# A change to a kernel

A Trainium2 kernel in Tile for eight cores. Each change is traced through the code before it is run; then its result is given, and at the end why.

## The inputs

From the reference program:

~~~python
kernel_name = 'mk_conv_seq_d1_conv_nchw256_4bc06a'
_drawn_inputs = setup_float32
def setup_float32(seed: int = 0):
    np.random.seed(seed)
    _w = jnp.asarray
    def _rec_inputs():
        import jax
        import jax.numpy as jnp
        _gk = jax.random.key(0)
        x = 7.22e-05 + 1 * jax.random.normal(jax.random.fold_in(_gk, 1), (32, 256, 32, 32), jnp.float32)
        return x
    x = _rec_inputs()
    def _L0_conv_setup():
        import jax, jax.numpy as jnp
        import numpy as np
        T_FRAME = 8
        BN_EPS = 1e-05
        def _conv1x1(x_flat, w, b):
            return jnp.einsum('oc,ncp->nop', w, x_flat) + b[None, :, None]
        key = jax.random.key(0)
        ks = jax.random.split(key, 9)
        N, C, H, W = (32, 256, 32, 32)
        scale = 1.0 / np.sqrt(C)
        return {'x': jax.random.normal(ks[0], (N, C, H, W), dtype=jnp.float32), 'w1': jax.random.normal(ks[1], (C, C), dtype=jnp.float32) * scale, 'b1': jax.random.normal(ks[2], (C,), dtype=jnp.float32) * 0.01, 'w2': jax.random.normal(ks[3], (C, C), dtype=jnp.float32) * scale, 'b2': jax.random.normal(ks[4], (C,), dtype=jnp.float32) * 0.01, 'w0': jax.random.normal(ks[5], (C, C), dtype=jnp.float32) * scale, 'b0': jax.random.normal(ks[6], (C,), dtype=jnp.float32) * 0.01, 'gamma': jax.random.normal(ks[7], (C,), dtype=jnp.float32) * 0.1 + 1.0, 'beta': jax.random.normal(ks[8], (C,), dtype=jnp.float32) * 0.01}
    _L0_conv_all = _L0_conv_setup()
    _L0_conv_in = {k: v for k, v in _L0_conv_all.items() if k in ('w1', 'b1', 'w2', 'b2', 'w0', 'b0', 'gamma', 'beta', )}
    del _L0_conv_all
    return {
        "x": x,
        "L0_conv_w1": _L0_conv_in["w1"],
        "L0_conv_b1": _L0_conv_in["b1"],
        "L0_conv_w2": _L0_conv_in["w2"],
        "L0_conv_b2": _L0_conv_in["b2"],
        "L0_conv_w0": _L0_conv_in["w0"],
        "L0_conv_b0": _L0_conv_in["b0"],
        "L0_conv_gamma": _L0_conv_in["gamma"],
        "L0_conv_beta": _L0_conv_in["beta"],
    }
def setup_float32(seed=0):
    import zlib
    import numpy as np
    out = dict(_drawn_inputs(seed))
    spreads = {}
    factors = {'L0_conv_b1': 8.0, 'L0_conv_b2': 8.0, 'L0_conv_b0': 8.0, 'L0_conv_beta': 8.0}
    for name, (base, spread) in spreads.items():
        noise = np.random.default_rng([zlib.crc32(name.encode()), seed]).standard_normal(out[name].shape)
        drawn = base * np.exp(spread * noise) if base else spread * noise
        out[name] = jnp.asarray(drawn.astype(out[name].dtype))
    for name, factor in factors.items():
        out[name] = (out[name] * factor).astype(out[name].dtype)
    return out
def setup_inputs():
    return {k: jnp.asarray(v).astype(jnp.bfloat16) for k, v in setup_float32(0).items()}
~~~

## The kernel

This version passes the check below.

~~~python
import contextlib
from concourse import bass, mybir
from concourse.libnrt import PhysicalAddress, logical_to_physical_core_id
from concourse.kernels.custom_comms.operand import get_peer_info
from concourse.masks import make_identity
BF = mybir.dt.bfloat16
F32 = mybir.dt.float32
F32R = mybir.dt.float32r
ET = mybir.EngineType
ACT = mybir.ActivationFunctionType
ALU = mybir.AluOpType
AX = mybir.AxisListType
P = 128
T = 8
NTOT = 32 * 1024
EPS = 1e-5
GROUP = [list(range(8))]
def input_shard_spec():
    return {"x": (("core_a", "core_b"), None, None, None)}
def route(arm, r):
    there = arm.logical - arm.logical % 8 + r
    p = PhysicalAddress.from_phys(
        logical_to_physical_core_id(there, arm.node_id_4, trn_type="TRN2"), node_id=arm.node_id_4)
    return get_peer_info(arm.pa, p)
def kernel(tc, ins, outs):
    nc = tc.nc
    with contextlib.ExitStack() as es:
        es.enter_context(tc.manual_schedule(engines={ET.PE, ET.Activation, ET.DVE, ET.SP}))
        body(tc, nc, ins, outs, es)
def body(tc, nc, ins, outs, es):
    out = outs[0]
    x = ins["x"]
    xv = x.rearrange("f (c p) y z -> f p c (y z)", p=P)
    keep = es.enter_context(tc.sbuf_pool(name="keep", bufs=1))
    ps = es.enter_context(tc.psum_pool(name="ps", bufs=1))
    pr = tc.sbuf_pool(name="pr", bufs=1, side="right")
    prE = pr.__enter__()
    pss = tc.psum_pool(name="pss", bufs=1, side="right")
    psS = pss.__enter__()
    psx = [tc.psum_pool(name="ps0", bufs=1)]
    psx.append(psx[0].__enter__())
    def S_tile(name):
        return psS.tile([P, 2, 512], F32, name=name, tag="S", bufs=2)
    def S3_tile(name):
        return psx[1].tile([P, 2, 512], F32, name=name, tag="S3", bufs=1)
    def u_tile(name, dt=F32, n=512):
        return ps.tile([P, n], dt, name=name, tag="u", bufs=2)
    turn, wide = [-1], [1]
    def c_tile(name, n=512):
        turn[0] += wide[0]
        if turn[0] % 4 < 2:
            return u_tile(name, n=n)
        return psx[1].tile([P, n], F32, name=name, tag="x", bufs=2)
    w1 = keep.tile([P, 2, 256], BF, name="w1")
    w2 = keep.tile([P, 2, 256], BF, name="w2")
    nc.sync.dma_start(out=w2[:], in_=ins["L0_conv_w2"].rearrange("(o p) c -> p o c", p=P))
    pid = nc.sync.partition_id()
    h = pid % 2
    w0 = keep.tile([P, 2, 256], BF, name="w0")
    xin = keep.tile([P, 2, T, 1024], BF, name="xin")
    vb = keep.tile([2, P], BF, name="vb")
    vecs = keep.tile([4, P], BF, name="vecs")
    def load_half(f, other, eng, h):
        start = 512 - h * 512 if other else h * 512
        eng.dma_start(out=xin[:, :, f, other * 512:(other + 1) * 512], in_=xv[f][:, :, bass.ds(start, 512)])
    def load_x(f):
        load_half(f, 0, nc.sync, h)
        load_half(f, 1, nc.sync, h)
    def row(nm):
        return ins[nm].rearrange("(o p) -> o p", p=P)
    nc.scalar.dma_start(out=w1[:], in_=ins["L0_conv_w1"].rearrange("(o p) c -> p o c", p=P))
    load_x(0)
    nc.sync.dma_start(out=w0[:], in_=ins["L0_conv_w0"].rearrange("(o p) c -> p o c", p=P))
    nc.scalar.dma_start(out=vb[:], in_=row("L0_conv_b1"))
    nc.gpsimd.dma_start(out=vecs[0:2, :], in_=row("L0_conv_gamma"))
    nc.gpsimd.dma_start(out=vecs[2:4, :], in_=row("L0_conv_beta"))
    w0T = keep.tile([P, 2, 256], BF, name="w0T")
    ident = keep.tile([P, P], BF, name="ident")
    make_identity(nc, ident[:])
    p1 = tc.sbuf_pool(name="p1", bufs=1)
    p1e = p1.__enter__()
    junk = p1e.tile([P, 512], BF, name="junk")
    nc.vector.memset(junk[:], 0.0)
    warm = S3_tile("warm")
    def warm_pe(n, cols=512):
        for _ in range(n):
            nc.tensor.matmul(warm[:, 0, 0:cols], lhsT=junk[:, 0:P], rhs=junk[:, 0:cols], start=True, stop=True)
    warm_pe(5)
    warm_pe(1, 256)
    z = keep.tile([P, 2, T, 512], BF, name="z")
    stat = keep.tile([P, 2, 2, T], F32, name="stat")
    nc.gpsimd.memset(stat[:], 0.0)
    pkt = [keep.tile([P, 4, 2], F32, name=f"pkt{hf}") for hf in range(2)]
    nmax = keep.tile([P, 28], F32, name="nmax")
    Lsum = keep.tile([P, 28], F32, name="Lsum")
    Rall = keep.tile([P, 28], F32, name="Rall")
    ones = keep.tile([P, 1], BF, name="ones")
    nc.gpsimd.memset(ones[:], 1.0)
    scr = keep.tile([P, 2], F32, name="scr")
    epst = keep.tile([P, 1], F32, name="epst")
    nc.gpsimd.memset(epst[:], EPS)
    load_x(1)
    load_x(2)
    for o in range(2):
        nc.sync.dma_start_transpose(out=w0T[:, :, o * P:(o + 1) * P], in_=w0[:, o, :])
    for f, o in ((3, 0), (3, 1), (4, 0), (5, 0), (6, 0), (7, 0), (4, 1), (5, 1), (6, 1), (7, 1)):
        load_half(f, o, nc.sync, h)
    m_sb = keep.tile([P, 2, 256], BF, name="m_sb")
    r_sb = keep.tile([P, 2], F32, name="r_sb")
    vcol = keep.tile([P, 4], F32, name="vcol")
    b1c = keep.tile([P, 2], BF, name="b1c")
    attn = [(0, 0)] + [(t - 1, t - 2) for t in range(2, T)]
    a_of = [0, 0] + list(range(1, 7))
    qs, ETs, VT = {}, {}, {}
    late = []
    def q_mm1(i, half, kh, bank, t=slice(0, 512)):
        nc.tensor.matmul(bank, lhsT=m_sb[:, kh, half * P:(half + 1) * P], rhs=xin[:, kh, attn[i][0], t],
                         start=kh == 0, stop=kh == 1)
    def q_mm(i, half, bank):
        for kh in range(2):
            q_mm1(i, half, kh, bank)
    def do_q0():
        q_tiles(0)
        ta, tb = slice(0, P), slice(P, 512)
        qa = [u_tile(f"q0a{half}", n=P)[:] for half in range(2)]
        qb = [S3_tile("q0b0")[:, 0, 0:384], S_tile("q0b1")[:, 0, 0:384]]
        q_mm1(0, 0, 0, qa[0], ta)
        q_mm1(0, 0, 0, qb[0], tb)
        q_mm1(0, 1, 0, qa[1], ta)
        q_mm1(0, 0, 1, qa[0], ta)
        q_mm1(0, 1, 1, qa[1], ta)
        q_mm1(0, 1, 0, qb[1], tb)
        q_mm1(0, 0, 1, qb[0], tb)
        q_mm1(0, 1, 1, qb[1], tb)
        for t, q in ((ta, qa), (tb, qb)):
            nc.vector.tensor_scalar(qs[0][:, 0, t], q[0], r_sb[:, 0:1], None, ALU.add)
            nc.scalar.activation(qs[0][:, 1, t], q[1], ACT.Identity, bias=r_sb[:, 1:2])
    def q_tiles(i):
        qs[i] = p1e.tile([P, 2, 512], BF, name=f"q{i}", tag="q", bufs=5)
        ETs[i] = (prE if i else keep).tile([P, 8, 512], BF, name=f"ET{i}")
    def q_half(i, half):
        if half == 0:
            q_tiles(i)
        bank = c_tile(f"qp{i}_{half}")
        q_mm(i, half, bank[:])
        if half:
            nc.scalar.activation(qs[i][:, half, :], bank[:], ACT.Identity, bias=r_sb[:, half:half + 1])
        else:
            nc.vector.tensor_scalar(qs[i][:, half, :], bank[:], r_sb[:, half:half + 1], None, ALU.add)
    def do_q(i, banks, on_act=False):
        q_tiles(i)
        for half in range(2):
            q_mm(i, half, banks[half])
        if on_act:
            nc.scalar.activation(qs[i][:, 0, :], banks[0], ACT.Identity, bias=r_sb[:, 0:1])
        else:
            nc.vector.tensor_scalar(qs[i][:, 0, :], banks[0], r_sb[:, 0:1], None, ALU.add)
        nc.scalar.activation(qs[i][:, 1, :], banks[1], ACT.Identity, bias=r_sb[:, 1:2])
    def flush():
        while late:
            late.pop(0)()
    def do_S(i, tb, tile=S_tile, between=None):
        f2 = attn[i][1]
        sp = tile(f"sp{i}_{tb}")
        k = i * 4 + tb
        for kh in range(2):
            for n in range(2):
                nc.tensor.matmul(sp[:, n, :], lhsT=qs[i][:, kh, tb * P:(tb + 1) * P],
                                 rhs=xin[:, kh, f2, n * 512:(n + 1) * 512], start=kh == 0, stop=kh == 1)
        nc.vector.tensor_reduce(nmax[:, k:k + 1], sp[:], AX.XY, ALU.max, negate=True)
        if between:
            between()
        flush()
        E = prE.tile([P, 1024], BF, name=f"E{i}_{tb}", tag="E", bufs=12)
        nc.scalar.activation(E[:], sp[:].rearrange("p n t -> p (n t)"), ACT.Exp, bias=nmax[:, k:k + 1],
                             accum_out=Lsum[:, k:k + 1])
        def norm():
            nc.vector.reciprocal(Rall[:, k:k + 1], Lsum[:, k:k + 1])
            if k < 26:
                nc.gpsimd.tensor_scalar(E[:], E[:], Rall[:, k:k + 1], 1.0, ALU.mult, ALU.mult)
            else:
                nc.vector.tensor_scalar(E[:], E[:], Rall[:, k:k + 1], None, ALU.mult)
            def transpose():
                nc.sync.dma_start_transpose(out=ETs[i][:, :, tb * P:(tb + 1) * P], in_=E[:])
            if held is None or k < 4:
                transpose()
            else:
                held.append(transpose)
        late.append(norm)
    held = []
    for f in range(T):
        VT[0, f] = (p1e if f < T - 1 else keep).tile([P, 8, P], BF, name=f"VT0_{f}", tag=f"VT0_{f}" if f < T - 1 else "VTl")
    def V_part(hf, f, kh, bank):
        if kh == 0 and hf:
            VT[1, f] = keep.tile([P, 8, P], BF, name=f"VT1_{f}", tag="VTl" if f == T - 1 else "VT1",
                                 bufs=1 if f == T - 1 else 3)
        for j in range(4):
            t = slice((kh * 4 + j) * P, (kh * 4 + j + 1) * P)
            for c in range(2):
                nc.tensor.matmul(bank[:, j * P:(j + 1) * P], lhsT=xin[:, c, f, t],
                                 rhs=w0T[:, c, hf * P:(hf + 1) * P], start=c == 0, stop=c == 1)
        def evac(act=kh == 1):
            dst = VT[hf, f][:, kh * 4:(kh + 1) * 4, :].rearrange("p j o -> p (j o)")
            if act:
                nc.scalar.copy(dst, bank)
            else:
                nc.vector.tensor_copy(dst, bank)
        return evac
    zps = {}
    def z_mm(hf, f, bank, js, t=slice(0, 512)):
        for j in js:
            nc.tensor.matmul(bank, lhsT=VT[hf, f][:, j, :], rhs=ETs[a_of[f]][:, j, t], start=j == 0, stop=j == 7)
    def z_stats(hf, f, bank, t=slice(0, 512), sums=None, later=False):
        s = [stat[:, hf, k, f:f + 1] for k in range(2)] if sums is None else sums
        n = t.stop - t.start
        sq = keep.tile([P, n], BF, name=f"sq{hf}_{f}_{n}", tag=f"sq{n}", bufs=1)
        nc.vector.tensor_scalar(z[:, hf, f, t], bank, 1.0, None, ALU.mult, ALU.add, accum_out=s[0])
        def square():
            return nc.scalar.activation(sq[:], bank, ACT.Square, scale=NTOT ** 0.5, accum_out=s[1])
        return square if later else square()
    rows = [slice(0, 256), slice(256, 384), slice(384, 512)]
    def z_last(hf):
        f, ones = order[hf][-1], []
        for th, t in enumerate(rows):
            bank = c_tile(f"zl{hf}_{th}", n=t.stop - t.start)[:]
            z_mm(hf, f, bank, range(8), t)
            k = [pkt[hf][:, 1 + th, i:i + 1] for i in range(2)]
            sq = keep.tile([P, t.stop - t.start], BF, name=f"sql{hf}_{th}", tag="sql", bufs=2)
            ones.append(nc.scalar.activation(sq[:], bank, ACT.Square, scale=NTOT ** 0.5, accum_out=k[1]))
            nc.vector.tensor_scalar(z[:, hf, f, t], bank, 1.0, None, ALU.mult, ALU.add, accum_out=k[0])
            if th == 0:
                nc.vector.tensor_reduce(pkt[hf][:, 0, 0:1], stat[:, hf, 0], AX.X, ALU.add)
                nc.vector.tensor_reduce(pkt[hf][:, 0, 1:2], stat[:, hf, 1], AX.X, ALU.add)
        return ones[1]
    order = [list(range(T)), [2, 3, 4, 5, 6, 7, 0, 1]]
    first = {}
    def prep_first(hf):
        first[hf] = zg, xb = [keep.tile([P, 3, 512], BF, name=f"{n}{hf}", tag=n, bufs=1) for n in ("zg", "xb")]
        f = order[hf][0]
        eng = nc.vector if hf else nc.gpsimd
        eng.tensor_scalar(zg[:], z[:, hf, f:f + 3, :], vcol[:, hf:hf + 1], 1.0, ALU.mult, ALU.mult)
        eng.tensor_scalar(xb[:], xin[:, hf, f:f + 3, 0:512], vcol[:, 2 + hf:3 + hf], 1.0, ALU.add, ALU.mult)
    vp = u_tile("vp", BF, 1024)
    nc.tensor.transpose(vp[:, 0:2], vb[:], ident[0:2, 0:2])
    nc.vector.tensor_copy(b1c[:], vp[:, 0:2])
    mp = [S_tile(f"mp{mh}") for mh in range(2)]
    for mh in range(2):
        for oh in range(2):
            nc.tensor.matmul(mp[mh][:, 0, 0:256], lhsT=w1[:, oh, mh * P:(mh + 1) * P], rhs=w2[:, oh, :],
                             start=oh == 0, stop=oh == 1)
    nc.vector.tensor_scalar(m_sb[:, 0, :], mp[0][:, 0, 0:256], 1.0 / 16, None, ALU.mult)
    nc.scalar.activation(m_sb[:, 1, :], mp[1][:, 0, 0:256], ACT.Identity, scale=1.0 / 16)
    rp = u_tile("rp")
    for mh in range(2):
        for oh in range(2):
            nc.tensor.matmul(rp[:, mh:mh + 1], lhsT=w2[:, oh, mh * P:(mh + 1) * P], rhs=b1c[:, oh:oh + 1],
                             start=oh == 0, stop=oh == 1)
    nc.vector.tensor_scalar(r_sb[:], rp[:, 0:2], 1.0 / 16, None, ALU.mult)
    do_q0()
    def prep_vecs():
        wp = c_tile("wp")[:].bitcast(BF)
        nc.tensor.transpose(wp[:, 0:4], vecs[:], ident[0:4, 0:4])
        nc.scalar.copy(vcol[:], wp[:, 0:4])
    def give_V(cc, sem, tiles):
        for arm in tc.SwitchCoreId([ET.Pool], n=256):
            i = route(arm, arm.logical % 8 ^ 1)
            for v in tiles:
                cc.remote_dma(v[:, 4:8, :], v[:, 0:4, :], remote_sem=sem, pid=i.peer_pid,
                              routing_id=i.peer_routing_id, dma_engine_mask=i.peer_dma_mask)
            cc.wait_inc(sem, bin(i.peer_dma_mask).count("1") * len(tiles), acquire=[v[:, 4:8, :] for v in tiles])
    def exchange():
        nonlocal held
        tiles = [VT[0, f] for f in range(T)]
        with tc.collective(replica_groups=GROUP, shared_outs=[v[:, 4:8, :] for v in tiles], sems=1, stream=2) as cc:
            give_V(cc, cc.sems[0], tiles)
        for transpose in held:
            transpose()
        held = None
    do_S(0, 0, S_tile)
    def q1():
        flush()
        do_q(1, [u_tile("q1a")[:], u_tile("q1b")[:]])
    do_S(0, 1, S_tile, between=q1)
    do_S(0, 2, S3_tile)
    do_S(0, 3, S_tile)
    do_q(2, [u_tile("q2a")[:], u_tile("q2b")[:]])
    do_S(1, 0, S_tile)
    do_S(1, 1, S3_tile)
    def swap_psx(n, four):
        psx[0].__exit__(None, None, None)
        psx[:] = [tc.psum_pool(name=f"ps{n}", bufs=1)]
        psx.append(psx[0].__enter__())
        turn[0], wide[0] = -1 if four else 0, four
    swap_psx(1, 1)
    def V0(f):
        V_part(0, f, 0, c_tile(f"v0_{f}")[:])(f % 2 == 1)
    def q(i):
        return [lambda: q_half(i, 0), lambda: q_half(i, 1)]
    def z0(f):
        def part(k):
            if k == 0:
                zps[f] = c_tile(f"z0_{f}")[:]
            z_mm(0, f, zps[f], range(2 * k, 2 * k + 2))
            if k == 3:
                z_stats(0, f, zps[f])
        return [lambda k=k: part(k) for k in range(4)]
    work = {6: [lambda: V0(0), lambda: V0(1)], 7: [lambda: V0(2), lambda: V0(3)],
            8: [lambda: V0(4), lambda: V0(5), lambda: V0(6)], 9: [lambda: V0(7)] + q(3), 10: q(4)}
    zs = [z0(f) for f in range(T - 1)]
    zq = q(5) + q(6) + zs[0] + zs[1] + zs[2] + zs[3] + zs[4] + zs[5] + zs[6]
    for u in range(11, 28):
        work[u] = [zq.pop(0) for _ in range(2 if u < 13 or u in (13, 16, 19) else 1)]
    work[12].append(prep_vecs)
    for u in range(6, 28):
        if u == 13:
            swap_psx(2, 0)
        tile = S3_tile if u >= 13 and u % 3 == 2 else S_tile
        first_S = u == 7
        if first_S:
            do_S(u // 4, u % 4, tile)
        for w in work[u]:
            w()
        if not first_S:
            do_S(u // 4, u % 4, tile)
        if u == 9:
            exchange()
    while len(zq) > 8:
        zq.pop(0)()
    flush()
    nc.scalar.activation(scr[:, 0:1], ones[:], ACT.Sqrt)
    swap_psx(3, 1)
    turn[0] = 1
    while zq:
        zq.pop(0)()
    prep_first(0)
    pss.__exit__(None, None, None)
    psy = es.enter_context(tc.psum_pool(name="psy", bufs=1, side="right"))
    def y_tile(name, n=512):
        return psy.tile([P, n], F32, name=name, tag="y", bufs=4)
    p1.__exit__(None, None, None)
    tail = es.enter_context(tc.sbuf_pool(name="tail", bufs=1))
    recv = [tail.tile([P, 8 - 1, T, 512], BF, name="recv0")]
    gath = [keep.tile([P, 32, 2], F32, name=f"gath{hf}") for hf in range(2)]
    def V1(f):
        return [V_part(1, f, kh, y_tile(f"v1_{f}_{kh}")[:]) for kh in range(2)]
    z_last(0)
    for k, f in enumerate(order[1][0:2]):
        V_part(1, f, 0, y_tile(f"v1_{f}_0")[:])(k == 1)
    def z1(f):
        bank = c_tile(f"z1_{f}")[:]
        z_mm(1, f, bank, range(8))
        return lambda later=False: z_stats(1, f, bank, later=later)
    sm = [keep.tile([P, 10], F32, name=f"sm{hf}") for hf in range(2)]
    def chain(hf):
        st, nvar, rstd, a, b, mg, nb = sm[hf][:, 0:2], *(sm[hf][:, 2 + i:3 + i] for i in range(6))
        g, be = vcol[:, hf:hf + 1], vcol[:, 2 + hf:3 + hf]
        zg, xb = first[hf]
        zo = [z[:, hf, f, :] for f in order[hf][0:3]]
        nc.vector.tensor_reduce(st, gath[hf][:].rearrange("p r k -> p k r"), AX.X, ALU.add)
        nc.vector.scalar_tensor_tensor(nvar, st[:, 0:1], st[:, 0:1], st[:, 1:2], ALU.mult, ALU.subtract)
        nc.vector.scalar_tensor_tensor(mg, st[:, 0:1], 1.0 / NTOT, g, ALU.mult, ALU.mult)
        nc.vector.tensor_scalar(nvar, nvar, 0.0, None, ALU.min)
        nc.scalar.activation(rstd, nvar, ACT.Sqrt, scale=-1.0 / (NTOT * NTOT), bias=epst[:])
        for k in range(2):
            nc.vector.tensor_scalar(zg[:, k, :], zg[:, k, :], mg, None, ALU.subtract)
        nc.vector.reciprocal(rstd, rstd)
        nc.scalar.activation(zg[:, 1, :], zg[:, 1, :], ACT.Identity, scale=rstd)
        nc.vector.scalar_tensor_tensor(nb, mg, -1.0, rstd, ALU.mult, ALU.mult)
        nc.vector.scalar_tensor_tensor(zo[0], zg[:, 0, :], rstd, xb[:, 0, :], ALU.mult, ALU.add)
        nc.scalar.activation(zg[:, 2, :], zg[:, 2, :], ACT.Identity, bias=nb, scale=rstd)
        nc.vector.tensor_tensor(a, g, rstd, ALU.mult)
        nc.vector.tensor_tensor(b, nb, be, ALU.add)
        nc.vector.tensor_tensor(zo[1], zg[:, 1, :], xb[:, 1, :], ALU.add)
        f = order[hf][3]
        nc.vector.tensor_scalar(z[:, hf, f, :], z[:, hf, f, :], a, b, ALU.mult, ALU.add)
        nc.vector.tensor_tensor(zo[2], zg[:, 2, :], xb[:, 2, :], ALU.add)
        add_x(hf, f)
        return a, b
    def add_x(hf, f):
        nc.vector.tensor_tensor(z[:, hf, f, :], z[:, hf, f, :], xin[:, hf, f, 0:512], ALU.add)
    def scale_z(hf, f, a, b):
        nc.scalar.activation(z[:, hf, f, :], z[:, hf, f, :], ACT.Identity, bias=b, scale=a)
    ov = out.rearrange("(v t) (h p) y x -> v h p t (y x)", v=4, h=2)
    n_sem = 17
    def broadcast(cc, sems, hf):
        inc = cc.remote_dma_broadcast_einops(gath[hf][:].rearrange("p (r a) k -> p r (a k)", a=4),
                                             pkt[hf][:].rearrange("p a k -> p (a k)"), remote_sem=sems[15],
                                             repeat="R p f -> S p R f")
        cc.wait_inc(sems[15], inc, acquire=[gath[hf][:]])
    pairs = [[slice(o[2 * k], o[2 * k] + 2) for k in range(4)] for o in order]
    def halves(p):
        return [slice(p.start, p.start + 1), slice(p.start + 1, p.stop)]
    def stores(cc, sems, hf, hold=None):
        parts = halves(pairs[hf][0]) + pairs[hf][1:]
        for arm in tc.SwitchCoreId([ET.Pool, ET.SP], n=256):
            r = arm.logical % 8
            if r == 0:
                cc.wait_entry_barrier(synchronizes=[])
                def send(dst, src):
                    return nc.sync.dma_start(out=dst, in_=src)
                def store(s, fs, hf=hf):
                    src = recv[hf][:, s - 1, fs] if s else z[:, hf, fs]
                    return send(ov[s // 2, hf][:, fs, (s % 2) * 512:(s % 2) * 512 + 512], src)
                def store2(s, fs):
                    if hf == 0 and fs is parts[-1]:
                        return
                    if fs.stop - fs.start > 1:
                        store(s, fs)
                        store(s + 1, fs)
                    else:
                        send(ov[s // 2, hf][:, fs.start].rearrange("p (r a) -> p r a", r=2),
                             recv[hf][:, s - 1:s + 1, fs.start])
                own = halves(pairs[hf][0]) + halves(pairs[hf][1])
                if hf:
                    last = pairs[0][-1]
                    for s, fs in [(2, p) for p in halves(last)] + [(s, last) for s in range(3, 8)]:
                        one = store(s, fs, 0)
                        if fs.start == last.start and s == 2:
                            tc.add_manual_dep(one.ins, hold.ins.name, mybir.DependencyInfo(
                                mybir.DependencyClass.Sync, mybir.DependencyReason.DATA), reason="behind the sums")
                        if s > 5:
                            store(0, own.pop(0))
                for fs in own:
                    store(0, fs)
                for k, fs in enumerate(parts):
                    cc.wait_inc(sems[k], 16 * 3, acquire=[recv[hf][:, 0:3, fs]])
                    store(1, fs)
                    store2(2, fs)
                    for s in (4, 6):
                        cc.wait_inc(sems[s // 2 * 5 - 5 + k], 8 * 2, acquire=[recv[hf][:, s - 1:s + 1, fs]])
                        store2(s, fs)
                    if k == 1:
                        store(0, parts[3])
                        store(0, parts[4])
            else:
                i = route(arm, 0)
                for k, fs in enumerate(parts):
                    cc.remote_dma(recv[hf][:, r - 1, fs], z[:, hf, fs], remote_sem=sems[max(r // 2 - 1, 0) * 5 + k],
                                  pid=i.peer_pid, routing_id=i.peer_routing_id, dma_engine_mask=i.peer_dma_mask)
    o1 = order[1]
    with tc.collective(replica_groups=GROUP, shared_outs=[gath[0][:], recv[0][:]] + [VT[1, f][:, 4:8, :] for f in o1[0:2]], sems=2 * n_sem) as cc:
        broadcast(cc, cc.sems[n_sem:], 0)
        give_V(cc, cc.sems[2 * n_sem - 1], [VT[1, f] for f in o1[0:2]])
        v2, s0 = V1(o1[2]), z1(o1[0])
        v2[0](True)
        a, b = chain(0)
        s1, v3 = z1(o1[1]), V1(o1[3])
        for f in range(4, T):
            scale_z(0, f, a, b)
        v2[1](False)
        add_x(0, 4)
        add_x(0, 5)
        s0 = s0(True)
        add_x(0, 6)
        v3[0](False)
        add_x(0, 7)
        s0()
        v3[1]()
        s1()
        stores(cc, cc.sems[n_sem:], 0)
    for k in range(2, T - 2):
        z1(o1[k])()
        for ev in V1(o1[k + 2]):
            ev()
    prep_first(1)
    pr.__exit__(None, None, None)
    tail1 = es.enter_context(tc.sbuf_pool(name="tail1", bufs=1, side="right"))
    recv.append(tail1.tile([P, 8 - 1, T, 512], BF, name="recv1"))
    with tc.collective(replica_groups=GROUP, shared_outs=[gath[1][:]] + [recv[1][:]], sems=n_sem, stream=1) as cc:
        z1(o1[T - 2])()
        hold = z_last(1)
        broadcast(cc, cc.sems, 1)
        a, b = chain(1)
        for f in o1[4:]:
            scale_z(1, f, a, b)
            add_x(1, f)
        stores(cc, cc.sems, 1, hold)
    psx[0].__exit__(None, None, None)
~~~

## The check

Each version is built for the chip and then run in the instruction-level simulator with its race detector on. The run must end, and the outputs must be finite and agree with the reference within bounds. A version can fail by a data race, a semaphore race, a deadlock, NaN or inf, wrong values, a read of memory that it has not written, or a refusal by the build. The simulator fills memory that was never written with NaN and refuses most reads of bytes that still belong to an earlier tile. Tile gives a tile its slot at its first write; tiles of one tag take their slots in the order in which the code first writes them, while other ready work may be reordered; a deadlock over slots is found when the kernel is built.

## Change 1, to the kernel above

~~~diff
--- before.py
+++ after.py
@@ -192,8 +192,10 @@
         VT[0, f] = (p1e if f < T - 1 else keep).tile([P, 8, P], BF, name=f"VT0_{f}", tag=f"VT0_{f}" if f < T - 1 else "VTl")
     def V_part(hf, f, kh, bank):
         if kh == 0 and hf:
-            VT[1, f] = keep.tile([P, 8, P], BF, name=f"VT1_{f}", tag="VTl" if f == T - 1 else "VT1",
-                                 bufs=1 if f == T - 1 else 3)
+            if f < 2:
+                VT[1, f] = keep.tile([P, 8, P], BF, name=f"VT1_{f}")
+            else:
+                VT[1, f] = prE.tile([P, 1024], BF, name=f"VT1_{f}", tag="E", bufs=12)[:].rearrange("p (j o) -> p j o", j=8)
         for j in range(4):
             t = slice((kh * 4 + j) * P, (kh * 4 + j + 1) * P)
             for c in range(2):
@@ -261,13 +263,17 @@
         wp = c_tile("wp")[:].bitcast(BF)
         nc.tensor.transpose(wp[:, 0:4], vecs[:], ident[0:4, 0:4])
         nc.scalar.copy(vcol[:], wp[:, 0:4])
-    def give_V(cc, sem, tiles):
+    def give_V(cc, sem, tiles, wait=True):
         for arm in tc.SwitchCoreId([ET.Pool], n=256):
             i = route(arm, arm.logical % 8 ^ 1)
             for v in tiles:
                 cc.remote_dma(v[:, 4:8, :], v[:, 0:4, :], remote_sem=sem, pid=i.peer_pid,
                               routing_id=i.peer_routing_id, dma_engine_mask=i.peer_dma_mask)
-            cc.wait_inc(sem, bin(i.peer_dma_mask).count("1") * len(tiles), acquire=[v[:, 4:8, :] for v in tiles])
+            if wait:
+                wait_V(cc, sem, tiles, arm)
+    def wait_V(cc, sem, tiles, arm):
+        i = route(arm, arm.logical % 8 ^ 1)
+        cc.wait_inc(sem, bin(i.peer_dma_mask).count("1") * len(tiles), acquire=[v[:, 4:8, :] for v in tiles])
     def exchange():
         nonlocal held
         tiles = [VT[0, f] for f in range(T)]
@@ -344,14 +350,15 @@
     def V1(f):
         return [V_part(1, f, kh, y_tile(f"v1_{f}_{kh}")[:]) for kh in range(2)]
     z_last(0)
-    for k, f in enumerate(order[1][0:2]):
-        V_part(1, f, 0, y_tile(f"v1_{f}_0")[:])(k == 1)
+    own_V = [V_part(1, f, 0, y_tile(f"v1_{f}_0")[:]) for f in order[1][0:4]]
+    own_V[0](False)
+    own_V[1](True)
     def z1(f):
         bank = c_tile(f"z1_{f}")[:]
         z_mm(1, f, bank, range(8))
         return lambda later=False: z_stats(1, f, bank, later=later)
     sm = [keep.tile([P, 10], F32, name=f"sm{hf}") for hf in range(2)]
-    def chain(hf):
+    def chain(hf, between=None):
         st, nvar, rstd, a, b, mg, nb = sm[hf][:, 0:2], *(sm[hf][:, 2 + i:3 + i] for i in range(6))
         g, be = vcol[:, hf:hf + 1], vcol[:, 2 + hf:3 + hf]
         zg, xb = first[hf]
@@ -361,6 +368,8 @@
         nc.vector.scalar_tensor_tensor(mg, st[:, 0:1], 1.0 / NTOT, g, ALU.mult, ALU.mult)
         nc.vector.tensor_scalar(nvar, nvar, 0.0, None, ALU.min)
         nc.scalar.activation(rstd, nvar, ACT.Sqrt, scale=-1.0 / (NTOT * NTOT), bias=epst[:])
+        if between:
+            between()
         for k in range(2):
             nc.vector.tensor_scalar(zg[:, k, :], zg[:, k, :], mg, None, ALU.subtract)
         nc.vector.reciprocal(rstd, rstd)
@@ -390,7 +399,7 @@
     pairs = [[slice(o[2 * k], o[2 * k] + 2) for k in range(4)] for o in order]
     def halves(p):
         return [slice(p.start, p.start + 1), slice(p.start + 1, p.stop)]
-    def stores(cc, sems, hf, hold=None):
+    def stores(cc, sems, hf, hold=None, then=None):
         parts = halves(pairs[hf][0]) + pairs[hf][1:]
         for arm in tc.SwitchCoreId([ET.Pool, ET.SP], n=256):
             r = arm.logical % 8
@@ -411,6 +420,8 @@
                         send(ov[s // 2, hf][:, fs.start].rearrange("p (r a) -> p r a", r=2),
                              recv[hf][:, s - 1:s + 1, fs.start])
                 own = halves(pairs[hf][0]) + halves(pairs[hf][1])
+                if then:
+                    then(arm)
                 if hf:
                     last = pairs[0][-1]
                     for s, fs in [(2, p) for p in halves(last)] + [(s, last) for s in range(3, 8)]:
@@ -437,31 +448,37 @@
                 for k, fs in enumerate(parts):
                     cc.remote_dma(recv[hf][:, r - 1, fs], z[:, hf, fs], remote_sem=sems[max(r // 2 - 1, 0) * 5 + k],
                                   pid=i.peer_pid, routing_id=i.peer_routing_id, dma_engine_mask=i.peer_dma_mask)
+                    if then and k == 1:
+                        then(arm)
     o1 = order[1]
-    with tc.collective(replica_groups=GROUP, shared_outs=[gath[0][:], recv[0][:]] + [VT[1, f][:, 4:8, :] for f in o1[0:2]], sems=2 * n_sem) as cc:
+    with tc.collective(replica_groups=GROUP, shared_outs=[gath[0][:], recv[0][:]] + [VT[1, f][:, 4:8, :] for f in o1[0:4]], sems=2 * n_sem + 1) as cc:
         broadcast(cc, cc.sems[n_sem:], 0)
         give_V(cc, cc.sems[2 * n_sem - 1], [VT[1, f] for f in o1[0:2]])
-        v2, s0 = V1(o1[2]), z1(o1[0])
-        v2[0](True)
-        a, b = chain(0)
-        s1, v3 = z1(o1[1]), V1(o1[3])
+        own_V[2](True)
+        given = [VT[1, f] for f in o1[2:4]]
+        s0 = z1(o1[0])
+        def give_more():
+            own_V[3](True)
+            give_V(cc, cc.sems[2 * n_sem], given, False)
+        a, b = chain(0, give_more)
+        s1, v4 = z1(o1[1]), V1(o1[4])
         for f in range(4, T):
             scale_z(0, f, a, b)
-        v2[1](False)
         add_x(0, 4)
         add_x(0, 5)
         s0 = s0(True)
         add_x(0, 6)
-        v3[0](False)
+        v4[0](False)
         add_x(0, 7)
         s0()
-        v3[1]()
+        v4[1]()
         s1()
-        stores(cc, cc.sems[n_sem:], 0)
+        stores(cc, cc.sems[n_sem:], 0, then=lambda arm: wait_V(cc, cc.sems[2 * n_sem], given, arm))
     for k in range(2, T - 2):
         z1(o1[k])()
-        for ev in V1(o1[k + 2]):
-            ev()
+        if k + 3 < T:
+            for ev in V1(o1[k + 3]):
+                ev()
     prep_first(1)
     pr.__exit__(None, None, None)
     tail1 = es.enter_context(tc.sbuf_pool(name="tail1", bufs=1, side="right"))
~~~

### Trace

1. The diff, hunk by hunk.
   - `V_part`: `VT[1, f]` leaves tags "VT1" (3 bufs) and "VTl". Frames 0 and 1 get own tiles in `keep`; frames 2 to 7 become a view of a `prE` tile, tag "E", 12 bufs.
   - `give_V`/`wait_V`: the wait becomes separable.
   - After `z_last(0)`: four own-half V banks (tag "y") instead of two.
   - `chain`: a `between` call after the Sqrt.
   - `stores`: a `then(arm)` call in both arms.
   - First collective: frames 4 and 5 also come from the peer, semaphore 34 is added, and frame 6 becomes the locally computed one. The later loop computes V three ahead.

2. Shapes of the new V tile. The tile is `[P, 1024]` BF16, 2048 bytes, equal to E. `rearrange("p (j o) -> p j o", j=8)` gives `[P, 8, 128]`. Uses are `[:, kh*4:(kh+1)*4, :]` flattened to 512 columns, `[:, j, :]` as lhsT, and `v[:, 4:8, :]`; all are contiguous within a partition, so the operands stay legal. In `keep`, three slots of 2 KiB become two tiles of 2 KiB, and the E tag does not grow.

3. Do V tiles collide with E tiles? There are 28 E tiles (u = 0..27), so the next first writes are numbers 28 to 33, six tiles over 12 slots. Frames 2, 3, 4, 5, 6, 7 take the slots of E16 to E21. Those were last read by their `dma_start_transpose`, and Tile makes the first write of a slot wait for that release. The transposes were all issued: `held` is `None` after `exchange()`, and the last `flush()` precedes `z_last(0)`. No V tile reuses another V tile's slot.

4. Does a view outlive its pool? `pr.__exit__` follows the loop `for k in range(2, T - 2)`. With `order[1] = [2,3,4,5,6,7,0,1]`, z1 runs on 2 and 3 in the collective, then on 4, 5, 6, 7 for k = 2..5. After the exit only `z1(o1[6])` = frame 0 and `z_last(1)` = frame 1 remain, and those tiles are in `keep`, because `f < 2`. The split matches exactly.

5. Is every V complete before use? Frames 2 and 3: own half from `own_V[0]`, `own_V[1]`, other half from the first `give_V`. Frames 4 and 5: own half from `own_V[2]`, `own_V[3]`, other half from `given`. Frame 6: `V1(o1[4])` writes both halves. Loop: k=2 builds o1[5]=7, k=3 builds 0, k=4 builds 1, and k=5 gives k+3=8, skipped. Frame 7 is read at k=5 and built at k=2. All eight are covered.

6. Is the received half the right one? `load_half` puts a core's own 512 tokens in columns 0:512 and the peer's in 512:1024, with `h = pid % 2`. The peer is `arm.logical % 8 ^ 1`; its kh=0 part is this core's tokens 512:1024, landing in blocks 4 to 7. `ETs` uses that same order, since S is made from the same `xin`. Values agree.

7. PSUM banks. `own_V` opens v1_2_0, v1_3_0, v1_4_0, v1_5_0: four tiles of tag "y", `bufs=4`. The next y tiles, v1_6_0 and v1_6_1, reuse the banks of frames 2 and 3, evacuated by `own_V[0](False)` and `own_V[1](True)`, both written earlier. Does an engine wait backwards? PE runs the four V groups, z1(2), z1(3), V1(6). z1(2) needs the first exchange; V1(6) needs only those two evacuations. Neither is behind PE work that follows it. ACT runs `own_V[2]`, the Sqrt, then `own_V[3]`; the banks were filled before z1. No cycle. Later y tiles take the other two banks after `own_V[2]` and `own_V[3]`.

8. Semaphores. `sems=2*n_sem + 1` = 35. The store semaphores are 17..31 (index at most 10+4=14 in the slice), the broadcast is 17+15=32, the first gift 33, the new gift `cc.sems[34]`. No index is shared. Each `remote_dma` adds the popcount of its mask, two are sent, and `wait_V` waits for popcount times `len(tiles)` = 2. Only the peer increments it, so no partial count of another transfer can satisfy it.

9. Does every core wait? On r = 0 `then(arm)` runs before the stores; on r = 1..7 the line `if then and k == 1` runs it once, among five parts. The call with hf = 1 passes no `then`. Each core waits once.

10. Can the split wait hang? Core A's Pool waits in `stores` for peer B's sends in `give_more`. B's sends need B's evacuations of frames 4 and 5 and the first collective's entry; B reaches them ahead of its own `stores`. Those evacuations hang on the broadcast chain and not on A's `stores`. Core 0's later `recv` waits need other cores' sends, which need only their own pair's gift. The dependency is acyclic.

11. May the peer write blocks 4 to 7 too early? They are in `shared_outs`, so readiness covers them, as it covers `recv[0]`, also unwritten beforehand. For frames 4 and 5 this listing precedes `own_V[2](True)`; the local evacuation writes blocks 0:4 only, disjoint bytes. The slot belonged to E18 or E19, whose readers must finish before the slot is given.

12. May PE read frame 4 or 5 before arrival? `acquire=[v[:, 4:8, :] ...]` marks the written bytes in both arms, and `z1(o1[2])`, `z1(o1[3])` are traced after `stores`. The first z1 of the loop therefore carries that dependency. The Trainium skill's page "DMA: Bandwidth & Descriptors" says only the full completion count means all data landed, and the wait takes the full count.

13. Can a send still be reading `v[:, 0:4]` when `recv1` overlays `prE`? The send is recorded as a reader of the tile in its collective, and the pool exit and `recv[1]`'s entry in the next `shared_outs` come after. How the library closes a send is not printed; nothing printed removes that access.

14. The Sqrt neighbours: `between()` is placed after ACT has issued rstd and before DVE touches `zg`; it changes neither. `own_V[3](True)` writes V only.

15. Weighing. No fault was found. The riskiest new access is PE's read of blocks 4 to 7 of frames 4 and 5; `wait_V` with its `acquire`, run in every arm, closes it. The remaining doubt is the unprinted release of sent tiles and any limit on semaphores. The forecast is a pass.

Verdict before the run: it passes the check (chance of passing: 80 in 100).

### Result

The version passed the check.

## Why change 1 passed

A near version failed with a semaphore race:

~~~text
concourse.bass_interp.WorkerRaceCondition: Worker process crashed during simulation: 1 (exit code 1), 5 (exit code 1), 8 (exit code 1)
Worker 1 raised bass_rust.SemaphoreRace: DVE (I-26112) waits for semaphore $134 collective_33_88 >= 16, which can be met by core 7 (I-3177) (incremented it to 2), core 1 (I-3177) (incremented it to 4), core 2 (I-3177) (incremented it to 6), core 5 (I-3177) (incremented it to 8), core 1 (I-3975) (incremented it to 24) and also by core 1 (I-3975) (incremented it to 24), core 6 (I-3177) (incremented it to 26), core 0 (I-3177) (incremented it to 28): on hardware the wait may pass after either.
[cut]
~~~

From that version to this one:

~~~diff
--- before.py
+++ after.py
@@ -452,5 +452,5 @@
                         then(arm)
     o1 = order[1]
-    with tc.collective(replica_groups=GROUP, shared_outs=[gath[0][:], recv[0][:]] + [VT[1, f][:, 4:8, :] for f in o1[0:4]], sems=2 * n_sem) as cc:
+    with tc.collective(replica_groups=GROUP, shared_outs=[gath[0][:], recv[0][:]] + [VT[1, f][:, 4:8, :] for f in o1[0:4]], sems=2 * n_sem + 1) as cc:
         broadcast(cc, cc.sems[n_sem:], 0)
         give_V(cc, cc.sems[2 * n_sem - 1], [VT[1, f] for f in o1[0:2]])
@@ -460,5 +460,5 @@
         def give_more():
             own_V[3](True)
-            give_V(cc, cc.sems[2 * n_sem - 2], given, False)
+            give_V(cc, cc.sems[2 * n_sem], given, False)
         a, b = chain(0, give_more)
         s1, v4 = z1(o1[1]), V1(o1[4])
@@ -474,5 +474,5 @@
         v4[1]()
         s1()
-        stores(cc, cc.sems[n_sem:], 0, then=lambda arm: wait_V(cc, cc.sems[2 * n_sem - 2], given, arm))
+        stores(cc, cc.sems[n_sem:], 0, then=lambda arm: wait_V(cc, cc.sems[2 * n_sem], given, arm))
     for k in range(2, T - 2):
         z1(o1[k])()
~~~

The place most easily broken is the semaphore of the new gift. `give_V(cc, cc.sems[2 * n_sem], given, False)` and `wait_V(cc, cc.sems[2 * n_sem], given, arm)` use index 34, which exists because `sems=2 * n_sem + 1` allots 35. The stores use 17 to 31. The broadcast gets `cc.sems[n_sem:]` and takes `sems[15]`, index 17 + 15 = 32. The first gift uses 33. So within this collective the new count shares its slot with nothing.

The near version used `2 * n_sem - 2`, which is 32, the broadcast's own slot. Its message shows this: a DVE wait for `>= 16` could be met by increments of 2 from several cores together with core 1's `I-3975`, which lifts the count from 8 to 24. A step of 2 is the broadcast's push, 8 × 2 = 16 in all; the step of 16 is one gift DMA, since the near version puts nothing else on slot 32. The wait could pass with `gath[0]` incomplete.

The rule behind the message: a wait that different increments can meet may pass after either, when an increment that it did not count is ordered neither after the wait nor after the increments that it counted. The skill page on DMA gives the same arithmetic for two DMAs sharing one semaphore. The three places that differ between the versions all concern this slot.

Arrival is guarded by `acquire=[v[:, 4:8, :] for v in tiles]`, declared in both arms of `stores`, so the later z matmuls on frames 4 and 5 wait for the full count. Behaviour on a chip: not run.

The trace in hindsight. The forecast was right, and step 8 decided it: the recount gives stores 17 to 31, broadcast 32, first gift 33, new gift 34 of 35.

Step 10 is false in "Core A's Pool waits in `stores` for peer B's sends": by default `cc.wait_inc` executes nothing and holds no engine; later accesses to the acquired bytes wait. Step 9's "Each core waits once" is false likewise: each core declares the count once. Step 10 also errs in "which need only their own pair's gift": the sends into `recv` carry normalised `z`, which needs the sums of all eight cores, and they do not wait for the new gift to arrive. Of the two evacuations it ties to the broadcast chain, only frame 5's follows the Sqrt; `own_V[2](True)` comes before the chain. Step 12's account, through `acquire`, is the right one, so the verdict stands.

Steps 13 and 15 rested on the unprinted closing of sends. The simulator pass settles that doubt, and the one about a semaphore limit, for this build and simulation.

To carry over. When a change adds a remote transfer to a collective, turn every sliced semaphore index into its absolute number and check that the new one coincides with that of no transfer outside its wait's count, unless the increments left out are ordered after that wait or after the increments that it counts: here `sems[15]` of `cc.sems[n_sem:]` is index 32.
